# A change to a kernel

A Trainium2 kernel in Tile. Each change is traced through the code before it is run; then its result is given, and at the end why.

## The inputs

From the reference program:

~~~python
kernel_name = 'mk_pixart_seq_d1_seqx_r4_5fe24f'
~~~

The reference program's inputs, by name, type and shape:

~~~text
x: float32 [16, 256, 256]
cond_1024: float32 [16, 256]
ctx_1024: float32 [16, 256, 256]
L0_xcond_W_mod: float32 [256, 1536]
L0_xcond_b_mod: float32 [1536]
L0_xcond_W_qkv: float32 [256, 768]
L0_xcond_b_qkv: float32 [768]
L0_xcond_W_proj: float32 [256, 256]
L0_xcond_b_proj: float32 [256]
L0_xcond_W_qc: float32 [256, 256]
L0_xcond_b_qc: float32 [256]
L0_xcond_W_kvc: float32 [256, 512]
L0_xcond_b_kvc: float32 [512]
L0_xcond_W_cproj: float32 [256, 256]
L0_xcond_b_cproj: float32 [256]
L0_xcond_W_mlp1: float32 [256, 1024]
L0_xcond_b_mlp1: float32 [1024]
L0_xcond_W_mlp2: float32 [1024, 256]
L0_xcond_b_mlp2: float32 [256]
~~~

## The kernel

This version passes the check below. Parts that the changes do not touch are left out, as marked.

~~~python
from collections import defaultdict
from itertools import chain
from contextlib import ExitStack
import concourse.bass as bass
import concourse.tile as tile
from concourse import mybir
from concourse.masks import make_identity
from concourse._compat import with_exitstack
F32 = mybir.dt.float32
F32R = mybir.dt.float32r
AF = mybir.ActivationFunctionType
ALU = mybir.AluOpType
AX = mybir.AxisListType
P = 128
EPS = 1e-6
@with_exitstack
def pixart_block(
    ctx: ExitStack,
    tc: tile.TileContext,
    x, cond, ctxt,
    W_mod, b_mod, W_qkv, W_proj, b_proj, W_qc, W_kvc,
    W_cproj, b_cproj, W_mlp1, W_mlp2, b_mlp2, bias_rows,
    out,
):
    nc = tc.nc
    B, N, H = x.shape
    NH = 16
    HD = H // NH
    SCALE = HD ** -0.5
    NT = N // P
    KC = H // P
    MLP = W_mlp1.shape[1]
    NF = MLP // P
    class InOrder:
        def __init__(self, eng, on):
            self.eng, self.on = eng, on
        def __getattr__(self, op):
            f = getattr(self.eng, op)
            def issue(*a, **k):
                i = f(*a, **k)
                return tc.keep_in_program_order(i) if self.on else i
            return issue
    E_ = {'CUT': 8, 'LN': {'s': 'pool', 'c': 'pool', 'q': 'pool'}, 'ON': (1, 1, 1), 'L0': -16, 'L1': 1, 'S0': -7, 'A0': 0, 'T0': 1, 'S1': 5, 'A1': 7, 'L2': 9, 'T1': 9, 'S2': 32, 'AP': 23, 'DV': (0, 1), 'HP': (1, 0), 'BZ': {}, 'AV': {1: [(1, 2), (1, 3)], 9: [(0, 0), (0, 1)]}, 'AHEAD': (0, 0, 0, 0, 0, 2), 'TW': {(21, 6): 'cb', (23, 5): 'u0', (23, 7): 'u1', (25, 2): 'u2', (27, 3): 'u3', (27, 7): 'h2a', (28, 0): 'l2 h0p u5', (28, 2): 'h1p', (28, 4): 'h3p', (28, 7): 'u4 u6', (29, 0): 'l3d', (29, 1): 'l0', (29, 2): 'l1', (29, 7): 'h5p', (30, 1): 'u7 h6d h7p', (30, 3): 'h4p', (31, 1): 'l4 l6d', (31, 2): 'l5d x2', (31, 4): 'l7', (31, 7): 'b2'}, 'BE': 'G0 av P g0 A1 G1 G2 N1 F7 g1 S0 PF s2 G3 aT aL p2 a2 G4 x3 b3 S1 S2 T2 C r0 G5 S3 G6 S4 s3 CF x4 F8 g2 G7 S5 F9 p3 S6 G8 a3 r1 G9 F10 G10 T3 g3 b4 S7 s4 F11 S8 S9 F12 G11 p4 a4 F13 r2 S10 G12 x5', 'XP': 1, 'IL': 1, 'MF': 0, 'SH': 4, 'RAMP': 1, 'HA': 1, 'MP': 16, 'W': (7, 1, 0, 0), 'PRE': 'load z0kp silu b12 turn brow L0a z0qp L0b b4 L0d T0t hik scale lok sc1 lg L1a b5 T0h L1b T0l ld2 one0 shift b3 K0a bk hiq lc L1d lp L2a K0m loq K0h T1t K0y0p T1h K0l K0x0 bq hiv K0l0 T1l z1qp K0x1 K0l1 Q0a Q0m K1a K0y1p lov Q0h Q0l Q0x1 K1b Q0l0 bv z1kp V0a Q0l1 Q0x0 Q1a Q1b L2b Q1y0 K1x0 V0b K1l b9 Q0y0p Q0y1p Q1l', 'SL': {(-1, 0): 'L2c ld3 K1l0 K1y1', (-1, 1): 'Q1l0 T2t Q1y1 V1a T2h Q1x0 K1l1 K1x1 T2p', (-1, 2): 'wm V1b Q1x1 z2kp vone', (-1, 3): 'ga K1y0', (-1, 4): 'pb M0 Q1l1 ld4 gs L3a', (-1, 5): 'L3b L3p one1', (-1, 6): 'one2 K2a L3c K2m', (-1, 7): 'z2qp mods cb', (0, 0): 'gm lx sp0', (0, 2): 'sp1 sc2', (0, 3): 'sp3', (0, 6): 'sp2', (1, 4): 'sp4'}}
    PE = InOrder(nc.tensor, True)
    ACT, DVE, POOL, SP = (InOrder(e, True) for e in (nc.scalar, nc.vector, nc.gpsimd, nc.sync))
    const = ctx.enter_context(tc.tile_pool(name="const", bufs=1))
    work = ctx.enter_context(tc.tile_pool(name="work", bufs=2))
    dram = ctx.enter_context(tc.tile_pool(name="dram", bufs=2, space=bass.MemoryType.DRAM))
    psum = ctx.enter_context(tc.tile_pool(name="psum", bufs=2, space=bass.MemoryType.PSUM))
    LONG, SHORT = "gen", "tr"
    ps_turn = [0]
    def ps_gen(name, tag=None):
        if tag is None and ps_turn[0] is not None:
            ps_turn[0] ^= 1
            tag = (SHORT, LONG)[ps_turn[0]]
        tag = tag or SHORT
        return psum.tile([P, 512], F32, tag=tag, name=name, bufs=2)
    wz = const.tile([P, P], F32, name="wz")
    DVE.memset(wz, 0.0)
    ident = const.tile([P, P], F32, name="ident")
    make_identity(nc, ident)
    mhalf = const.tile([P, 2], F32, name="mhalf")
    POOL.memset(mhalf, -0.5)
    big = [const.tile([P, 2, 8, N], F32R, name=f"big{i}") for i in range(3)]
    vts = [const.tile([P, NT, NH, 32], F32, name=f"v{i}") for i in range(3)]
    mxs = [const.tile([P, 160], F32, name=f"mx{i}") for i in range(3)]
    for t_ in mxs:
        POOL.memset(t_, 0.0)
    wself = const.tile([P, 16, H], F32R, name="wself")
    ones = const.tile([8, N], F32, name="ones")
    DVE.memset(ones, 1.0)
    BMOD, BQKV, BQC, BKVC, BM1 = 0, 12, 18, 20, 24
    ct_ = work.tile([B, 2, H], F32, tag="qkh", name="c_sb", bufs=3)
    c_sb, th = ct_[:, 0], ct_[:, 1]
    SP.dma_start(c_sb, cond)
    X = {}
    def tok(ap, b):
        return ap[b].rearrange("(t p) h -> p t h", p=P)
    def load_x(b):
        X[b] = work.tile([P, NT, H], F32, tag="x", name=f"x_{b}", bufs=5)
        SP.dma_start(X[b], tok(x, b))
    brow = const.tile([32, P], F32, name="brow")
    def stage(w_ap, c0, name, tag="pt", bufs=5, t=None, q=SP):
        if t is None:
            t = work.tile([P, KC, H], F32, tag=tag, name=name, bufs=bufs)
        q.dma_start(t, w_ap[:, c0:c0 + H].rearrange("(k p) c -> p k c", p=P))
        return t
    def split(hi, lo, src, eng=POOL, hp=0):
        (DVE, POOL, ACT)[E_['HP'][hp]].tensor_copy(hi, src) if E_['HP'][hp] < 2 else ACT.copy(hi, src)
        eng.tensor_tensor(lo, src, hi, ALU.subtract)
    def wtile(name, c):
        return [const.tile([P, KC, c], F32R, name=f"{name}{s}") for s in ("h", "l")]
# ... lines 93 to 95 left out
    cpT = const.tile([P, 12, B], F32, name="cpT")
    bqkv = const.tile([P, 6, B], F32, name="bqkv")
    sc1 = const.tile([P, 2, 2, B], F32, name="sc1")
    bT = const.tile([P, 32], F32, name="bT")
    sT = const.tile([P, KC, B], F32, name="sT")
    cb = const.tile([P, H], F32, name="cb")
    gd = dram.tile([B, 4, H], F32, name="gd", bufs=1)
    cd = dram.tile([1, H], F32, name="cd", bufs=1)
    st = psum.tile([P, 2, 512], F32, tag="st", name="st", bufs=1)
    sp = [psum.tile([P, 512], F32, tag=f"s{r}", name=f"s{r}", bufs=1) for r in range(2)]
    spots = []
    def cols(dst, src, rhs, bias, name, pst=None):
        if pst is None:
            pst = st[:, len(spots) % 2, 2 * B * len(spots):]
# ... lines 110 to 119 left out
    def busy(n, where):
        for _ in range(n):
            PE.matmul(where[:, :P], wz, wz, start=True, stop=True)
    ts = [work.tile([P, 2, KC, H], F32, tag="pt", name=f"wf{i}", bufs=5) for i in range(3)]
    wm0, wm1, wk, wq, wv = (ts[i // 2][:, i % 2] for i in range(5))
    dummy = const.tile([P, 2], F32, name="dummy")
    def f_load():
        X[0] = work.tile([P, NT, H], F32, tag="x", name="x_0", bufs=5)
        ACT.dma_start(X[0], tok(x, 0))
        stage(W_mod, H, "", t=wm1)
        SP.dma_start(brow, bias_rows)
        stage(W_qkv, H, "", t=wk)
        stage(W_mod, 0, "", t=wm0)
        stage(W_qkv, 0, "", t=wq)
        load_x(1)
        stage(W_qkv, 2 * H, "", t=wv)
    def f_silu():
        ACT.activation(dummy, mhalf, AF.Tanh)
        ACT.activation(th, c_sb, AF.Tanh, scale=0.5)
        DVE.scalar_tensor_tensor(th, th, 1.0, c_sb, ALU.add, ALU.mult)
    def f_turn():
        pst = st[:, 1, 480:]
        for k in range(KC):
            PE.transpose(pst[:, k * B:(k + 1) * B], th[:, k * P:(k + 1) * P], ident[:B, :B])
        ACT.mul(sT.rearrange("p k b -> p (k b)"), pst[:, :KC * B], 0.5)
    def f_brow():
        pst = sp[1][:, :32]
        PE.transpose(pst[:, :32], brow, ident[:32, :32])
        ACT.copy(bT, pst[:, :32])
    def f_scale():
        cols(cpT[:, 2:4], [wm1], sT, bT[:, BMOD + 2:BMOD + 4], "scale")
    def f_sc1():
        DVE.tensor_scalar(sc1[:, 0], cpT[:, 2:4], 1.0, None, ALU.add)
    def f_shift():
        cols(cpT[:, 0:2], [wm0], sT, bT[:, BMOD:BMOD + 2], "shift")
    def f_b(i):
        w = (wq, wk, wv)[i]
        cols(bqkv[:, 2 * i:2 * i + 2], [w], cpT, bT[:, BQKV + 2 * i:BQKV + 2 * i + 2], "b" + "qkv"[i])
    def f_hi(i):
        ACT.copy((Wq, Wk, Wv)[i][0], (wq, wk, wv)[i])
    def f_lo(i):
        w = (Wq, Wk, Wv)[i]
        (POOL if i < 2 else DVE).tensor_tensor(w[1], (wq, wk, wv)[i], w[0], ALU.subtract)
    gA = []
    def f_loads_g():
        gb = work.tile([B, 2, 2, H], F32, tag="pt", name="gb", bufs=5)
        gA.extend([gb[:, 0], gb[:, 1], stage(W_mod, 2 * H, "wga", "g", 3)])
        SP.dma_start(gA[1][:, 0], b_mod[2 * H:3 * H].partition_broadcast(B))
    def f_loads_p():
        gA.append(stage(W_proj, 0, "wp_f", "g", 3))
        SP.dma_start(gA[1][:, 1], b_proj.partition_broadcast(B))
    cB = []
    def f_loads_c():
        cB.extend([const.tile([1, H], F32, name="bc"), stage(W_cproj, 0, "wcp_f", "x1", 7)])
        SP.dma_start(cB[0], b_cproj.partition_broadcast(1))
    def f_ga():
        pst = ps_gen("ps_ga")
        for k in range(KC):
            PE.matmul(pst[:B, :H], sT[:, k], gA[2][:, k], start=(k == 0), stop=(k == KC - 1))
        DVE.tensor_tensor(gA[0][:, 0], pst[:B, :H], gA[1][:, 0], ALU.add)
    def f_pb():
        pst = ps_gen("ps_pb")
        for k in range(KC):
            PE.matmul(pst[:B, :H], bqkv[:, 4 + k], gA[3][:, k], start=(k == 0), stop=(k == KC - 1))
        DVE.tensor_tensor(gA[0][:, 1], pst[:B, :H], gA[1][:, 1], ALU.add)
    def f_gs():
        POOL.tensor_tensor(gA[0][:, 1], gA[0][:, 1], gA[0][:, 0], ALU.mult)
        SP.dma_start(gd[:, 0:2], gA[0])
    def f_cb():
        pst = ps_gen("ps_cb")
        for k in range(KC):
            PE.matmul(pst[:1, :H], bT[:, BKVC + 2 + k:BKVC + 3 + k], cB[1][:, k],
                      start=(k == 0), stop=(k == KC - 1))
        DVE.tensor_tensor(cB[0], pst[:1, :H], cB[0], ALU.add)
        SP.dma_start(cd, cB[0])
    def f_loads_x():
        cB.extend([stage(W_kvc, 0, "wkc_f", "g", 3), stage(W_qc, 0, "wqc_f", "c", 2),
                   stage(W_kvc, H, "wvc_f", "x1", 7)])
    def f_split(i):
        w = (Wp, Wkc, Wqc, Wvc, Wcp)[i]
        split(w[0], w[1], (gA, cB, cB, cB, cB)[i][(3, 2, 3, 4, 1)[i]])
    wm = []
    def f_wm():
        wm.extend(stage(W_mod, c * H, f"wmod{c}", "x1", 7) for c in (3, 4))
        gm.append(stage(W_mod, 5 * H, "wmod5", "x1", 7))
        gm.append(work.tile([B, 2, H], F32, tag="x1", name="gB", bufs=7))
        SP.dma_start(gm[1][:, 0], b_mod[5 * H:6 * H].partition_broadcast(B))
        SP.dma_start(gm[1][:, 1], b_mlp2.partition_broadcast(B))
    gm = []
    def f_gm():
        w, gB = gm
        pst = ps_gen("ps_gm")
        for k in range(KC):
            PE.matmul(pst[:B, :H], sT[:, k], w[:, k], start=(k == 0), stop=(k == KC - 1))
        DVE.tensor_tensor(gB[:, 0], pst[:B, :H], gB[:, 0], ALU.add)
        POOL.tensor_tensor(gB[:, 1], gB[:, 1], gB[:, 0], ALU.mult)
        SP.dma_start(gd[:, 2:4], gB)
    def f_mods():
        cols(cpT[:, 6:10], wm, sT, bT[:, BMOD + 6:BMOD + 10], "mods", ps_gen("ps_mods"))
    def f_sc2():
        DVE.tensor_scalar(sc1[:, 1], cpT[:, 8:10], 1.0, None, ALU.add)
    class Box:
        pass
    def layernorm(src, name):
        o = Box()
        def stats():
            o.st = work.tile([P, NT, 6], F32, tag="bnst", name=f"st_{name}")
            for t in range(NT):
                DVE.bn_stats(o.st[:, t], src()[:, t])
        def rstd(power=True):
            o.mv = work.tile([P, NT, 2], F32, tag="bnmv", name=f"mv_{name}")
            for t in range(NT):
                DVE.bn_aggr(o.mv[:, t], o.st[:, t])
            o.rs = work.tile([P, NT], F32, tag="rstd", name=f"rs_{name}")
            if power:
                o.pow()
        def pow():
            POOL.tensor_scalar(o.rs, o.mv[:, :, 1], EPS, None, ALU.add)
            POOL.tensor_tensor(o.rs, o.rs, mhalf, ALU.pow)
        def apply(eng=E_['LN'].get(name[0])):
            o.xn = work.tile([P, NT, H], F32, tag="xn", name=f"xn_{name}", bufs=3)
            for t in range(NT):
                if eng == "act":
                    ACT.activation(o.xn[:, t], src()[:, t], AF.Identity, bias=o.nb[:, t:t + 1],
                                   scale=o.rs[:, t:t + 1])
                else:
                    (DVE if eng == "dve" else POOL).tensor_scalar(
                        o.xn[:, t], src()[:, t], o.mv[:, t, 0:1], o.rs[:, t:t + 1],
                        ALU.subtract, ALU.mult)
        def shift():
            o.nb = work.tile([P, NT], F32, tag="nb", name=f"nb_{name}")
            POOL.tensor_scalar(o.nb, o.mv[:, :, 0], -1.0, None, ALU.mult)
            POOL.tensor_tensor(o.nb, o.nb, o.rs, ALU.mult)
        o.steps, o.pow, o.shift = [stats, rstd, apply], pow, shift
        return o
    def whole(pieces, o):
        for i, p in enumerate(pieces):
            PE.transpose(o.ps[:, i * P:(i + 1) * P], p, ident)
    HALF = 0.53
    def after(name):
        gate = PE.nop()
        tc.add_manual_dep(gate.ins, name, mybir.DependencyInfo(
            mybir.DependencyClass.Sync, mybir.DependencyReason.DATA), reason="one bank, two halves of the array")
    def half_turns(pieces, o):
        done = []
        def half(h):
            rows = slice(64 * h, 64 * h + 64)
            for i, p in enumerate(pieces):
                if i == 0 and done:
                    after(done[0])
                ins = PE.transpose(o.ps[:, i * P + 64 * h:i * P + 64 * h + 64], p[rows], ident[rows, rows])
                if i == len(pieces) - 1:
                    done.append(ins.ins.name)
                yield HALF
        return half(0), half(1)
    def transposed(src, name, scale=None, pool=False, bias=None):
        o = Box()
        def pieces():
            o.ps = ps_gen(f"psT_{name}", SHORT)
            return [src()[:, t, f * P:(f + 1) * P] for f in range(KC) for t in range(NT)]
        def turn():
            whole(pieces(), o)
        def halves():
            return half_turns(pieces(), o)
        def evac():
            y = o.y = work.tile([P, KC, N], F32, tag="y", name=f"y_{name}", bufs=2)
            if scale is None:
                ACT.copy(y.rearrange("p k n -> p (k n)"), o.ps)
            else:
                for f in range(KC):
                    ACT.activation(y[:, f], o.ps[:, f * N:(f + 1) * N], AF.Identity, scale=scale[f],
                                   bias=bias[f] if bias else 0.0)
        def cut():
            hi = work.tile([P, KC, N], F32R, tag="xTh", name=f"xTh_{name}", bufs=5)
            lo = work.tile([P, KC, N], F32R, tag="xTl", name=f"xTl_{name}", bufs=5)
            o.xT = (hi, lo)
            POOL.tensor_copy(hi, o.y)
            POOL.tensor_tensor(lo, o.y, hi, ALU.subtract)
        def high():
            hi = work.tile([P, KC, N], F32R, tag="xTh", name=f"xTh_{name}", bufs=5)
            lo = work.tile([P, KC, N], F32R, tag="xTl", name=f"xTl_{name}", bufs=5)
            o.xT = (hi, lo)
            if scale is None:
                ACT.copy(hi.rearrange("p k n -> p (k n)"), o.ps)
            else:
                for f in range(KC):
                    ACT.activation(hi[:, f], o.ps[:, f * N:(f + 1) * N], AF.Identity, scale=scale[f])
        def low():
            hi, lo = o.xT
            if scale is None:
                DVE.tensor_tensor(lo.rearrange("p k n -> p (k n)"), o.ps,
                                  hi.rearrange("p k n -> p (k n)"), ALU.subtract)
            else:
                for f in range(KC):
                    DVE.scalar_tensor_tensor(lo[:, f], o.ps[:, f * N:(f + 1) * N], scale[f],
                                             hi[:, f], ALU.mult, ALU.subtract)
        def low_pool():
            hi, lo = o.xT
            y = work.tile([P, KC, N], F32, tag="y", name=f"y_{name}", bufs=2)
            if scale is None:
                ACT.copy(y.rearrange("p k n -> p (k n)"), o.ps)
            else:
                for f in range(KC):
                    ACT.activation(y[:, f], o.ps[:, f * N:(f + 1) * N], AF.Identity, scale=scale[f])
            POOL.tensor_tensor(lo, y, hi, ALU.subtract)
        o.parts = [turn, high, low]
        o.low_pool, o.low_dve = low_pool, low
        o.turn, o.high, o.low = turn, high, low_pool if pool else low
        o.halves, o.evac, o.cut = halves, evac, cut
        return o
    def mm3(dst, W, f, xT):
        n = 0
        for k in range(KC):
            for a, b in ((W[0], xT[0]), (W[0], xT[1]), (W[1], xT[0])):
                PE.matmul(dst, a[:, k, f * P:(f + 1) * P], b[:, k],
                          start=(n == 0), stop=(n == 3 * KC - 1))
                n += 1
    def mm3_tok(dst, xT, t, W, kn=KC, start=True, stop=True):
        n = 0
        for k in range(kn):
            for a, b in ((xT[0], W[0]), (xT[0], W[1]), (xT[1], W[0])):
                PE.matmul(dst, a[:, k, t * P:(t + 1) * P], b[:, k],
                          start=(start and n == 0), stop=(stop and n == 3 * kn - 1))
                n += 1
    def lane(o, half):
        rows = slice(half * 64, half * 64 + 64)
        if half:
# ... lines 347 to 363 left out
    def lane0(x):
        if x:
            x.ps, x.fresh = ps_gen(f"ps_{x.name}", LONG), True
        return lane(x, 0) if x else iter(())
    def lane1(y):
        return lane(y, 1) if y else iter(())
    def take(it, n):
        for _ in range(n):
            yield next(it, 1)
    def beside(a, b):
        ab, at = [chain(*a), chain(*b)], [0, 0]
        while min(at) < 1e9:
            i = at[1] < at[0]
            at[i] += next(ab[i], 1e9)
    def to_stack(W, src, bias, dst, which, name):
        o = Box()
        lo_row = (2, 1)[which]
        o.W, o.src, o.tok, o.name = W, src, False, name
        def first():
            o.ps = ps_gen(f"ps_{name}", LONG)
            mm3(o.ps[:, 0:N], W, 0, src.xT)
        def third():
            mm3(o.ps[:, N:], W, 1, src.xT)
        def second():
            third()
            high()
        def high():
            o.hi = work.tile([P, KC, N], F32R, tag="qkh", name=f"h_{name}", bufs=3)
            for f in range(KC):
                ACT.activation(o.hi[:, f], o.ps[:, f * N:(f + 1) * N], AF.Identity, bias=bias[f])
        def low():
            o.lo = work.tile([P, KC, N], F32R, tag="qkl", name=f"l_{name}", bufs=3)
            for f in range(KC):
                DVE.scalar_tensor_tensor(o.lo[:, f], o.ps[:, f * N:(f + 1) * N], bias[f], o.hi[:, f],
                                         ALU.add, ALU.subtract)
        def low_pool():
            o.lo = work.tile([P, KC, N], F32R, tag="qkl", name=f"l_{name}", bufs=3)
            y = work.tile([P, KC, N], F32, tag="A", name=f"y_{name}", bufs=1)
            for f in range(KC):
                ACT.activation(y[:, f], o.ps[:, f * N:(f + 1) * N], AF.Identity, bias=bias[f])
            POOL.tensor_tensor(o.lo, y, o.hi, ALU.subtract)
        def send(f, part, q=SP):
            row = f * 64 + ((0, 3 - lo_row)[part] if part < 2 else lo_row)
            q.dma_start(dst[row:row + 4 * HD - 3:4].bitcast(F32), (o.hi if part < 2 else o.lo)[:, f].bitcast(F32))
        def send_all():
            for part in range(3):
                for f in range(KC):
                    send(f, part)
# ... lines 412 to 419 left out
        return o
    def to_v(W, src, vt, name):
        o = Box()
        o.W, o.src, o.tok, o.name = W, src, True, f"v_{name}"
        def first():
            o.ps = ps_gen(f"psv_{name}", SHORT)
            mm3_tok(o.ps[:, 0:H], src.xT, 0, W)
        def second():
            mm3_tok(o.ps[:, H:], src.xT, 1, W)
            keep()
        def keep():
            ACT.copy(vt[:, :, :, 0:HD], o.ps.rearrange("p (t h i) -> p t h i", t=NT, h=NH))
# ... lines 432 to 435 left out
    G = {}
    X2d = dram.tile([B, N, H], F32, name="x2d", bufs=1)
    def load(u):
        if u.kind == "s":
            load_x(u.b)
        elif u.kind == "m":
            mlp_load(u.b)
        else:
            u.ct = work.tile([P, NT, H], F32, tag="c", name=f"c_{u.b}")
            SP.dma_start(u.ct, tok(ctxt, u.b))
    def bc_t(ap):
        return ap.unsqueeze(1).to_broadcast([P, NT, H])
    def build_pre(u):
        b = u.b
        u.mx = mxs[u.n % 3]
        if u.kind == "s":
            ln = layernorm(lambda: X[b], f"s{b}")
            u.ln = [ln]
            T = transposed(lambda: ln.xn, f"s{b}", [sc1[:, 0, f, b:b + 1] for f in range(KC)])
# ... lines 455 to 458 left out
        else:
            lc = layernorm(lambda: u.ct, f"c{b}")
            lx = layernorm(lambda: X1[b], f"q{b}")
            u.ln = [lc, lx]
            Tc = transposed(lambda: lc.xn, f"c{b}", pool=True)
            Tx = transposed(lambda: lx.xn, f"q{b}", pool=True)
            u.T = [Tc, Tx]
            u.K = to_stack(Wkc, Tc, [bT[:, BKVC + f:BKVC + f + 1] for f in range(KC)], u.k, 1, f"kc{b}")
            u.Q = to_stack(Wqc, Tx, [bT[:, BQC + f:BQC + f + 1] for f in range(KC)], u.q, 0, f"qc{b}")
            u.V = to_v(Wvc, Tc, u.v, f"c{b}")
    def build_post(u):
        b, name = u.b, f"{u.kind}{u.b}"
        W = Wp if u.kind == "s" else Wcp
        o = Box()
        def begin():
            if u.kind == "c":
                return
            G[b] = work.tile([P, 2, H], F32, tag="g", name=f"g_{b}", bufs=3)
            SP.dma_start(G[b].rearrange("p a h -> p (a h)"),
                         gd[b, 0:2].rearrange("a h -> (a h)").partition_broadcast(P))
        def gate():
            if u.kind == "c":
                return
            o.xg = work.tile([P, NT, H], F32, tag="x1", name=f"xg_{b}", bufs=7)
            POOL.tensor_tensor(o.xg, X[b], bc_t(G[b][:, 1]), ALU.add)
        def pieces(hf):
            o.ps = ps_gen(f"psA{hf}_{name}", SHORT)
            return [u.oT[hf][:, r, t * P:(t + 1) * P] for t in range(NT) for r in range(2)]
        def turn(hf):
            whole(pieces(hf), o)
        def halves(hf):
            return half_turns(pieces(hf), o)
        def norm(hf):
            if hf == 0:
                o.A = work.tile([P, NT, H], F32, tag="A", name=f"A_{name}", bufs=1)
            pv = o.ps.rearrange("p (x h c) -> p x h c", x=4, h=4)
            rc = work.tile([P, 4, 4, 1], F32, tag="rc", name=f"rc{hf}_{name}")
            DVE.reciprocal(rc, pv[:, :, :, HD:HD + 1])
            A = o.A.rearrange("p t (r f) -> p (t r) f", r=2)[:, :, 64 * hf:64 * hf + 64]
            DVE.tensor_tensor(A.rearrange("p x (h i) -> p x h i", h=4),
                              pv[:, :, :, 0:HD], rc.to_broadcast([P, 4, 4, HD]), ALU.mult)
        aT = transposed(lambda: o.A, f"a{name}", pool=True)
        def proj(half):
            if half == 0:
                o.ps = ps_gen(f"psP_{name}")
            for t in range(NT):
                for k in range(KC):
                    for a, b in (((1, 0),) if half else ((0, 0), (0, 1))):
                        PE.matmul(o.ps[:, t * H:(t + 1) * H], aT.xT[a][:, k, t * P:(t + 1) * P], W[b][:, k],
                                  start=(half == t == k == b == 0), stop=(half == 1 and t == NT - 1 and k == KC - 1),
                                  skip_group_check=True)
        def end():
            t1 = work.tile([P, NT, H], F32, tag="t1", name=f"t1_{name}")
            o.t1 = t1
            ACT.copy(t1.rearrange("p t h -> p (t h)"), o.ps)
        def add():
            t1 = o.t1
            if u.kind == "s":
                POOL.tensor_tensor(t1, t1, bc_t(G[b][:, 0]), ALU.mult)
                X1[b] = o.xg
                POOL.tensor_tensor(X1[b], o.xg, t1, ALU.add)
            else:
                POOL.tensor_tensor(t1, t1, X1[b], ALU.add)
                o.out = t1
        def store():
            if u.kind == "c":
                SP.dma_start(tok(X2d, b), o.out)
        def finish():
            o.out = work.tile([P, NT, H], F32, tag="t1", name=f"t1_{name}")
            DVE.tensor_tensor(o.out.rearrange("p t h -> p (t h)"), o.ps,
                              X1[b].rearrange("p t h -> p (t h)"), ALU.add)
            store()
        o.finish = finish
        o.W, o.src, o.tok, o.name = W, aT, True, f"P_{name}"
        o.aT, o.begin, o.gate, o.turn, o.norm, o.proj, o.end, o.add, o.store = aT, begin, gate, turn, norm, proj, end, add, store
        u.post, o.halves, o.n = o, halves, u.n
    def heads(g):
        return [(par, 2 * g + j) for j in range(2) for par in range(2)]
    turn_of_s = [0]
    def side(home, r):
        return home[r] if isinstance(home, (list, tuple)) else home[:, r]
    def s_tile(u, g, par, t, bank=None, home=sp):
        alone = bank is None
        if alone:
# ... lines 543 to 545 left out
        for j in range(2):
            PE.matmul(side(home, bank)[:, j * N:(j + 1) * N],
                      u.q[par * 64:par * 64 + 63, 2 * g + j, t * P:(t + 1) * P],
                      u.k[par * 64:par * 64 + 63, 2 * g + j, :], start=True, stop=True)
            if j == 0:
                yield 1
        mx = u.mx[:, 128 * (g // 2):128 * (g // 2) + 16].rearrange("p (r a t) -> p r a t", r=2, a=4)
        a = slice(2 * (g % 2), 2 * (g % 2) + 2)
        if alone or apart:
            DVE.tensor_reduce(mx[:, par, a, t], side(home, bank).rearrange("p (j n) -> p j n", j=2),
                              AX.X, ALU.max)
        elif bank == 1:
            DVE.tensor_reduce(mx[:, :, a, t], home.rearrange("p r (j n) -> p r j n", j=2),
                              AX.X, ALU.max)
        yield 1
    def m_part(u, hf):
        u.pm = ps_gen(f"psm_{u.n}_{hf}", SHORT)
        PE.transpose(u.pm[:, :P], u.mx[:, 32 * hf:32 * hf + P], ident)
        m_send(u, hf)
    def m_halves(u, hf):
        o = Box()
        o.ps = u.pm = ps_gen(f"psm_{u.n}_{hf}", SHORT)
        return half_turns([u.mx[:, 32 * hf:32 * hf + P]], o)
    def m_send(u, hf):
        m = work.tile([P, P], F32R, tag="m", name=f"m_{u.n}_{hf}", bufs=1)
        at = 96 * hf
        ACT.mul(m[at:at + 16], u.pm[at:at + 16, :P], -1.0)
        SP.dma_start(u.q[63:128:64, 4 * hf:4 * hf + 4, :].bitcast(F32), m[at:at + 16].bitcast(F32))
    def t_part(u, pair, par, st):
        for c in range(NT):
            PE.matmul(side(st, par)[:, c * N:(c + 1) * N],
                      u.k[par * 64:par * 64 + 64, pair, c * P:(c + 1) * P],
                      u.q[par * 64:par * 64 + 64, pair, :], start=True, stop=True)
            if c == 0:
                yield 1
        yield 1
    def exp(u, pair, st):
        u.pt[pair] = work.tile([P, 2, NT, N], F32, tag="pt", name=f"pt_{u.n}_{pair}", bufs=5)
        if isinstance(st, list):
            for r in range(2):
                ACT.activation(u.pt[pair][:, r].rearrange("p c n -> p (c n)"), st[r], AF.Exp, scale=SCALE)
            return
        ACT.activation(u.pt[pair].rearrange("p r c n -> p (r c n)"), st.rearrange("p r n -> p (r n)"),
                       AF.Exp, scale=SCALE)
    later = []
    def exps():
        for f in later:
            f()
        later.clear()
    def in_turn(*pieces):
        for _ in range(2):
            for f in pieces:
                next(f)
    def av_part(u, g):
        if g % 2 == 0:
            u.po = ps_gen(f"o_{u.n}_{g}", SHORT).rearrange("p (g n) -> p g n", g=2)
        for c in range(NT):
            for h in range(4):
                par, pair = g % 2, g // 2 * 4 + h
                PE.matmul(u.po[h * 32:(h + 1) * 32, g % 2], u.v[:, c, par * 8 + pair], u.pt[pair][:, par, c],
                          start=(c == 0), stop=(c == NT - 1), tile_position=(0, h * 32))
        if g % 2 == 1:
            oT = work.tile([P, 2, N], F32, tag="oT", name=f"oT_{u.n}_{g}")
            last = u.n == nu - 1 and g == 3
            (DVE.tensor_copy if last else ACT.copy)(oT.rearrange("p g n -> p (g n)"),
                                                    u.po.rearrange("p g n -> p (g n)"))
            u.oT.append(oT)
    seq = [("s", b) for b in range(5)]
    for b in range(B):
        if b + 5 < B:
            seq.append(("s", b + 5))
        seq.append(("c", b))
    units = []
    for n, (kind, b) in enumerate(seq):
        u = Box()
        u.n, u.kind, u.b = n, kind, b
        u.qk, u.v = big[n % 3], vts[n % 3]
        u.q, u.k = u.qk[:, 0], u.qk[:, 1]
        u.oT, u.pt = [], {}
        units.append(u)
    nu = len(units)
    M = {}
    def mlp_load(b):
        m = M[b] = M.get(b) or Box()
        if not hasattr(m, "h"):
            m.h, m.hT, m.kept = {}, {}, []
        m.xt = work.tile([P, NT, H], F32, tag="x" if b > 1 else "c", name=f"x2_{b}", bufs=5 if b > 1 else 2)
        SP.dma_start(m.xt, tok(X2d, b))
        m.ln = layernorm(lambda: m.xt, f"m{b}")
    def mlp_bias(b):
        POOL.tensor_tensor(M[b].xt, M[b].xt, bc_t(cb), ALU.add)
    def mlp_stats(b, power=False):
        M[b].ln.steps[0]()
        M[b].ln.steps[1](power)
    def mlp_apply(b):
        M[b].ln.steps[2]("dve")
    def mlp_gates(b):
        m = M[b]
        m.g = work.tile([P, 2, H], F32, tag="g", name=f"gm_{b}", bufs=3)
        SP.dma_start(m.g.rearrange("p a h -> p (a h)"),
                     gd[b, 2:4].rearrange("a h -> (a h)").partition_broadcast(P))
    def mlp_residual(b):
        m = M[b]
        m.xg = work.tile([P, NT, H], F32, tag="x1", name=f"xmg_{b}", bufs=7)
        DVE.tensor_tensor(m.xg, m.xt, bc_t(m.g[:, 1]), ALU.add)
    def mlp_T(b):
        m = M[b]
        pst = ps_gen(f"psT_m{b}", SHORT)
        for f in range(KC):
            for t in range(NT):
                PE.transpose(pst[:, f * N + t * P:f * N + (t + 1) * P],
                             m.ln.xn[:, t, f * P:(f + 1) * P], ident)
        y = work.tile([P, KC, N], F32, tag="y", name=f"xTf_m{b}", bufs=2)
        hi, lo = (Wkc, Wqc)[b % 2]
        for f in range(KC):
            DVE.tensor_scalar(y[:, f], pst[:, f * N:(f + 1) * N], sc1[:, 1, f, b:b + 1],
                              cpT[:, 6 + f, b:b + 1], ALU.mult, ALU.add)
        if b in E_['DV']:
            DVE.tensor_copy(hi, y)
# ... lines 665 to 670 left out
    TURN = 6
    def mlp_turn(b):
        m = M[b]
        m.z = work.tile([P, 4, KC, NT * 32], F32, tag="xn", name=f"z_{b}", bufs=3)
        m.y = work.tile([P, 4, KC, NT * 32], F32, tag="y", name=f"yT_{b}", bufs=2)
        for t in range(NT):
            DVE.transpose(m.z[:, :, :, 32 * t:32 * t + 32].rearrange("p j k c -> p k j c"),
                          m.ln.xn[:, t].rearrange("p (k c j) -> p k j c", k=KC, j=4))
        for a in range(4):
            SP.dma_start(m.y[:, a].rearrange("p k c -> p (k c)"),
                         m.z[32 * a:32 * a + 32].rearrange("r j k c -> r j (k c)"))
    def mlp_turned(b):
        m = M[b]
        hi, lo = m.xT = (Wkc, Wqc)[b % 2]
        for f in range(KC):
            DVE.tensor_scalar(m.z[:, :, f], m.y[:, :, f], sc1[:, 1, f, b:b + 1],
                              cpT[:, 6 + f, b:b + 1], ALU.mult, ALU.add)
        y = m.z.rearrange("p a k c -> p k a c")
        hi, lo = [w.rearrange("p k (a c) -> p k a c", a=4) for w in (hi, lo)]
        DVE.tensor_copy(hi, y)
        DVE.tensor_tensor(lo, y, hi, ALU.subtract)
    NCH = NF // 2
    def mlp_first(b, c):
        ph = ps_gen(f"ph_{b}_{c}", LONG).rearrange("p (j n) -> p j n", j=2)
        for j in range(2):
            mm3(ph[:, j], W1, 2 * c + j, M[b].xT)
        M[b].h[c] = ph
    def to_hidden(b, c, src, park):
        o = Box()
        o.W, o.src, o.tok, o.name = [w[:, :, c * 2 * P:(c + 1) * 2 * P] for w in W1], src, False, f"h_{b}_{c}"
        def keep():
            kept = park() if callable(park) else park
            for j in range(2):
                f = BM1 + 2 * c + j
                ACT.activation(kept[:, j], o.ps[:, j * N:(j + 1) * N], AF.Identity, bias=bT[:, f:f + 1])
            M[b].h[c] = kept
            M[b].kept.append(c)
# ... lines 708 to 710 left out
    def ahead_of_mlp(n, b):
        u = Box()
        u.n, u.kind, u.b = n, "m", b
        m = M[b] = M.get(b) or Box()
        if not hasattr(m, "h"):
            m.h, m.hT, m.kept = {}, {}, []
        return u
    def mlp_gelu(b, c):
# ... lines 719 to 722 left out
        hf, hh, hl = [work.tile([P, 2, N], t, tag=tag, name=f"{n}_{b}_{c}", bufs=bufs)
# ... lines 724 to 737 left out
    def mlp_second(b, c):
# ... lines 739 to 742 left out
        done = c == NCH - 1
        if done:
            t1 = work.tile([P, NT, H], F32, tag="t1", name=f"mt_{b}")
            y = work.tile([P, NT, H], F32, tag="x1", name=f"y_{b}", bufs=7)
# ... lines 747 to 764 left out
    def tail_word(w):
# ... lines 766 to 772 left out
        if c == "u":
            if j < 4:
                wf[j] = stage(W_mlp1, j * H, f"w1_{j}", "x")
            else:
                wf[j] = work.tile([P, 2, H], F32, tag="x", name=f"w2_{j}", bufs=5)
# ... lines 778 to 787 left out
    at = defaultdict(list)
    u0, u1 = units[:2]
    def one_rows(i):
        for par in range(2):
            SP.dma_start(big[i][par * 64 + 63:par * 64 + 64, 1].bitcast(F32), ones)
# ... lines 793 to 839 left out
    for i in range(5):
        word[f"sp{i}"] = lambda i=i: f_split(i)
    word["vone"] = lambda: [POOL.memset(v[:, :, :, HD:], 1.0) for v in vts]
    for n, f in (("load", f_load), ("silu", f_silu), ("turn", f_turn), ("brow", f_brow),
                 ("scale", f_scale), ("sc1", f_sc1), ("shift", f_shift),
                 ("lg", f_loads_g), ("lp", f_loads_p), ("lc", f_loads_c), ("lx", f_loads_x),
                 ("ga", f_ga), ("pb", f_pb), ("gs", f_gs), ("cb", f_cb),
                 ("wm", f_wm), ("mods", f_mods), ("sc2", f_sc2), ("gm", f_gm)):
        word[n] = f
    for i in range(3):
        for n, f in (("b", f_b), ("hi", f_hi), ("lo", f_lo)):
            word[n + "qkv"[i]] = lambda f=f, i=i: f(i)
    for w in E_['PRE'].split():
        word[w]()
    for p, ws in E_['SL'].items():
        at[p] += [word[w] for w in ws.split()]
    ACT.on, POOL.on, SP.on = E_['ON']
    tail = []
    for i in range(3):
        b = i if i < 2 else 0
        u = ahead_of_mlp(nu + i, b)
        u.T, u.ln = [], []
        if i < 2:
            u.ln = [layernorm(lambda b=b: M[b].xt, f"m{b}")]
            u.T = [transposed(lambda u=u: u.ln[0].xn, f"m{b}", [sc1[:, 1, f, b:b + 1] for f in range(KC)],
                              bias=[cpT[:, 6 + f, b:b + 1] for f in range(KC)])]
            M[b].src = u.T[0]
        places = (("g", 3), ("g", 3), ("x1", 7)), (("x1", 7), 0, 1), (None,)
        def park(i, c):
            tag = places[i][c]
            if isinstance(tag, tuple):
                return lambda: work.tile([P, 2, N], F32, tag=tag[0], name=f"hk_{i}_{c}", bufs=tag[1])
            return tag if tag is None else vts[2].rearrange("p t (a h) i -> p t a (h i)", a=2)[:, tag]
        u.K = to_hidden(b, 0 if i < 2 else 3, M[b].src, park(i, 0))
        if i < 2:
            u.Q, u.V = to_hidden(b, 1, M[b].src, park(i, 1)), to_hidden(b, 2, M[b].src, park(i, 2))
        tail.append(u)
    def unit(n):
        return units[n] if 0 <= n < nu else None
    def later_unit(n):
        return tail[n - nu] if nu <= n < nu + len(tail) else unit(n)
    def visit(n, k, home=sp):
        v, e = unit(n + 1), k
        s = t = none
        if v:
            s = [s_tile(v, e // 2, par, e % 2, par, home) for par in range(2)]
        if n >= 0:
            bank = sp if n == nu - 1 and k % 2 else st
            t = [t_part(units[n], k, par, bank) for par in range(2)]
            later.append(lambda: exp(units[n], k, bank))
        return s, t
    none = (), ()
    PLAN = [
        ("kh", "s t m1", "m1 t s", "m1s kH E o1 add gate kl"),
        ("c1", "s t Q12", "t P2 s P10", "L1 ld kL E"),
        ("", "s t T pe A1 V3", "s t Q4 T A1 Q1", "hadd E L2 Te Tc c2"),
        ("", "s t V9", "Q1 t s Q6", "E n1"),
        ("qh store", "s t", "s t qH", "E L3 o0 ql qL"),
        ("", "t s a E m0 K6", "t s V4 a m0 V2", "ae ac m0s e5 lc s1"),
        ("", "s t K1 A0 K5 U E", "V2 t s V4 U A0", "begin e6 Vk Ue s6"),
        ("", "s t P12", "K2 t s K1 K9", "E n0 Uc s7 e7"),
    ]
    lanes = {}
    def beat(n, k):
        if n < 0:
            s, t = visit(n, k, (st, sp)[k % 2])
            beside([s[0]], [s[1]])
            return
        cur, prev, nxt = unit(n), unit(n - 1), unit(n + 1)
        q2, q3, q4 = (v if v and v.n >= m else None
                      for v, m in zip(map(later_unit, (n + 2, n + 3, n + 4)), (1, 2, 3)))
        p1, p2, p3 = (v and v.post for v in map(unit, (n - 1, n - 2, n - 3)))
        whole_p = prev and prev.n == nu - 2
        if p2 and p2.n > nu - 3:
            p2 = None
        if p3 and p3.n > nu - 4:
            p3 = None
        lc = q4 if q4 and q4.kind == "c" else None
        ls = q4 if q4 and q4.kind in ("s", "m") and q4.ln else None
        lx = q3 if q3 and q3.kind == "c" else None
        late = lx and lx.b in (0, B - 2, B - 1)
        early = lc if lc and lc.b not in (0, B - 2, B - 1) else None
        c5 = unit(n + 5)
        ln = lambda v, i: lambda *a: v.ln[i].steps
        def attention(v, hf):
            if v:
                av_part(v, 2 * hf)
                av_part(v, 2 * hf + 1)
        on = lambda v, f: f if v else lambda: None
        T1 = lx and (lx.T[1],)
        do = {
            "E": exps, "o1": lambda: attention(prev, 1), "o0": lambda: attention(cur, 0),
            "kh": on(q2, lambda: q2.K.high()), "kl": on(q2, lambda: q2.K.low()),
            "kH": on(q2, lambda: q2.K.send_high()), "kL": on(q2, lambda: q2.K.send_low()),
            "qh": on(q2 and hasattr(q2, "Q"), lambda: q2.Q.high()), "ql": on(q2 and hasattr(q2, "Q"), lambda: q2.Q.low()),
            "qH": on(q2 and hasattr(q2, "Q"), lambda: q2.Q.send_high()), "qL": on(q2 and hasattr(q2, "Q"), lambda: q2.Q.send_low()),
            "Vk": on(q2 and hasattr(q2, "V"), lambda: q2.V.keep()),
            "m1s": lambda: m_send(cur, 1), "m0s": on(nxt, lambda: m_send(nxt, 0)),
            "Te": on(q3 and q3.T, lambda: q3.T[0].evac()), "Tc": on(q3 and q3.T, lambda: q3.T[0].cut()),
            "Ue": on(lx, lambda: lx.T[1].evac()), "Uc": on(lx, lambda: lx.T[1].cut()),
            "ae": on(p1, lambda: p1.aT.evac()), "ac": on(p1, lambda: p1.aT.cut()),
            "n1": on(p1, lambda: p1.norm(1)), "n0": lambda: cur.post.norm(0),
            "pe": on(p2, lambda: p2.end()), "hadd": on(p2 and (p2.n == nu - 3), lambda: (p2.add(), p2.store())),
            "add": on(p3, lambda: p3.add()), "gate": on(p1, lambda: p1.gate()),
            "store": on(p3, lambda: p3.store()), "begin": lambda: cur.post.begin(),
            "ld": on(ls and n > 0, lambda: load(ls)),
            "lc": on(c5 and c5.kind == "c", lambda: load(c5)),
            "c1": on(lc, lambda: lc.ln[0].steps[0]()),
            "c2": on(lc or ls and ls.kind == "m", lambda: [f() for f in lc.ln[0].steps[1:]] if lc else mlp_bias(ls.b)),
            "s1": on(ls, lambda: ls.ln[0].steps[0]()),
            "s6": on(ls, lambda: ls.ln[0].steps[1]()),
            "s7": on(ls, lambda: ls.ln[0].steps[2]()),
            "e5": on(early, lambda: early.ln[1].steps[0]()),
            "e6": on(early, lambda: early.ln[1].steps[1]()),
            "e7": on(early, lambda: early.ln[1].steps[2]()),
            "L1": on(late, lambda: lx.ln[1].steps[0]()), "L2": on(late, lambda: (lx.ln[1].steps[1](), lx.ln[1].shift())),
            "L3": on(late, lambda: lx.ln[1].steps[2]("act")),
        }
        turn = {
            "m1": lambda: m_halves(cur, 1), "m0": on(nxt, lambda: m_halves(nxt, 0)),
            "T": on(q3 and q3.T, lambda: q3.T[0].halves()),
            "U": on(lx, lambda: lx.T[1].halves()),
            "A1": on(p1, lambda: p1.halves(1)), "A0": lambda: cur.post.halves(0),
            "a": on(p1, lambda: p1.aT.halves()),
        }
        on_x = {"Q": (q2, "Q"), "V": (q2, "V"), "K": (q3, "K"), "P": (None if whole_p else p1, None)}
        on_y = {"Q": (q2, "Q"), "V": (q2, "V"), "K": (q3, "K"), "P": (p2, None)}
        def piece(word, i, visits, made):
            c, num = word[0], word[1:]
            if word in visits:
                yield from visits[word][i]
            elif word in do:
                do[word]()
            elif c in on_x and num:
                v, f = (on_x, on_y)[i][c]
                if v and (f is None or hasattr(v, f)):
                    key = (v if f is None else getattr(v, f)), i
                    if key not in lanes:
                        lanes[key] = (lane0, lane1)[i](key[0])
                    yield from take(lanes[key], int(num))
                else:
                    yield from [1] * int(num)
            else:
                if word not in made:
                    made[word] = turn[word]() or none
                yield from made[word][i]
        before, x, y, then = PLAN[k]
        for w in before.split():
            do[w]()
        home = sp
        s, t = visit(n, k, home)
        made = {}
        xs, ys = ([piece(w, i, {"s": s, "t": t}, made) for w in (x, y)[i].split()] for i in range(2))
        beside(xs, ys)
        for w in then.split():
            do[w]()
    ps_turn[0] = None
    for n in range(-1, nu):
        ACT.on = E_['ON'][0] or n >= nu - 1
        for k in range(8):
            beat(n, k)
            for f in at[n, k]:
                f()
            for w in E_['TW'].get((n, k), "").split():
                tail_word(w)
    last, o, q = units[-1], units[-1].post, units[-2].post
    chunks = [(b, c) for b in range(B) for c in range(NCH)]
    M[0].h[3] = tail[2].K.ps.rearrange("p (j n) -> p j n", j=2)
    for b in range(2):
        M[b].xT = M[b].src.xT
    done = {
        "av": lambda: (av_part(last, 2), av_part(last, 3)), "P": lambda: (q.proj(0), q.proj(1)), "PF": q.finish,
        "A1": lambda: o.turn(1), "N1": lambda: o.norm(1), "aT": o.aT.turn, "aL": lambda: (o.aT.high(), o.aT.low_dve()),
        "C": lambda: (o.proj(0), o.proj(1)), "CF": o.finish,
    }
    ACT.on = True
    for w in E_['BE'].split():
        done[w]() if w in done else tail_word(w)
    for i, (b, c) in list(enumerate(chunks))[12:]:
        ACT.on = i < E_['AP']
        by_dma = [d if d < B and d >= TURN else None for d in range(b + 1, b + 4)]
# ... lines 1021 to 1054 left out
_P = 'L0_xcond_'
_INS = ['x', 'cond_1024', 'ctx_1024'] + [_P + n for n in (
    'W_mod', 'b_mod', 'W_qkv', 'W_proj', 'b_proj', 'W_qc', 'W_kvc',
    'W_cproj', 'b_cproj', 'W_mlp1', 'W_mlp2', 'b_mlp2')] + ['bias_rows']
_OUTS = [((16, 256, 256), 'float32')]
def _layout(inputs):
    import numpy as _np
    def heads_inner(a):
        s = a.shape
        return a.reshape(s[:-1] + (s[-1] // 128, 8, 16)).swapaxes(-1, -2).reshape(s)
# ... lines 1065 to 1072 left out
def kernel(**inputs):
# ... lines 1074 to 1080 left out
    for name, a in _layout(inputs).items():
        arrays[f"in_{name}_dram"] = a
        args.append(nc.dram_tensor(f"in_{name}_dram", a.shape, _mybir.dt.from_np(a.dtype), kind="ExternalInput").ap())
    for i, (shape, dtype) in enumerate(_OUTS):
        dt = _mybir.dt.from_np(_np.dtype(dtype))
        args.append(nc.dram_tensor(f"out_{i}_dram", shape, dt, kind="ExternalOutput").ap())
# ... lines 1087 to 1091 left out
~~~

## The check

Each version is built for the chip and then run in the instruction-level simulator with its race detector on. The run must end, and the outputs must be finite and agree with the reference within bounds. A version can fail by a data race, a semaphore race, a deadlock, NaN or inf, wrong values, a read of memory that it has not written, or a refusal by the build. The simulator fills memory that was never written with NaN and refuses most reads of bytes that still belong to an earlier tile. Tile gives a tile its slot at its first write; tiles of one tag take their slots in the order in which the code first writes them, while other ready work may be reordered; a deadlock over slots is found when the kernel is built.

## Change 1, to the kernel above

~~~diff
--- before.py
+++ after.py
@@ -197,7 +197,17 @@
                    stage(W_kvc, H, "wvc_f", "x1", 7)])
     def f_split(i):
         w = (Wp, Wkc, Wqc, Wvc, Wcp)[i]
-        split(w[0], w[1], (gA, cB, cB, cB, cB)[i][(3, 2, 3, 4, 1)[i]])
+        if i in (0, 4):
+            f_rows(i // 4)
+        split(w[0], w[1], turned[i] if i in turned else cB[(0, 2, 3, 4)[i]])
+    turned = {}
+    def f_rows(i):
+        w_ap = (W_proj, W_cproj)[i]
+        t = turned[4 * i] = work.tile([P, KC, H], F32, tag="x1", name=f"wrow{i}", bufs=7)
+        src = w_ap.rearrange("(a k g r) c -> k g a r c", a=2, k=2, g=2)
+        for k in range(KC):
+            for g in range(2):
+                SP.dma_start(t[64 * g:64 * g + 64, k], src[k, g])
     wm = []
     def f_wm():
         wm.extend(stage(W_mod, c * H, f"wmod{c}", "x1", 7) for c in (3, 4))
@@ -491,12 +501,11 @@
         def norm(hf):
             if hf == 0:
                 o.A = work.tile([P, NT, H], F32, tag="A", name=f"A_{name}", bufs=1)
-            pv = o.ps.rearrange("p (x h c) -> p x h c", x=4, h=4)
-            rc = work.tile([P, 4, 4, 1], F32, tag="rc", name=f"rc{hf}_{name}")
+            pv = o.ps.rearrange("p (t g c) -> p t g c", t=NT, g=8)
+            rc = work.tile([P, NT, 8, 1], F32, tag="rc", name=f"rc{hf}_{name}")
             DVE.reciprocal(rc, pv[:, :, :, HD:HD + 1])
-            A = o.A.rearrange("p t (r f) -> p (t r) f", r=2)[:, :, 64 * hf:64 * hf + 64]
-            DVE.tensor_tensor(A.rearrange("p x (h i) -> p x h i", h=4),
-                              pv[:, :, :, 0:HD], rc.to_broadcast([P, 4, 4, HD]), ALU.mult)
+            A = o.A[:, :, P * hf:P * hf + P].rearrange("p t (g i) -> p t g i", g=8)
+            DVE.tensor_tensor(A, pv[:, :, :, 0:HD], rc.to_broadcast([P, NT, 8, HD]), ALU.mult)
         aT = transposed(lambda: o.A, f"a{name}", pool=True)
         def proj(half):
             if half == 0:
@@ -596,20 +605,35 @@
         for _ in range(2):
             for f in pieces:
                 next(f)
-    def av_part(u, g):
-        if g % 2 == 0:
-            u.po = ps_gen(f"o_{u.n}_{g}", SHORT).rearrange("p (g n) -> p g n", g=2)
-        for c in range(NT):
-            for h in range(4):
-                par, pair = g % 2, g // 2 * 4 + h
-                PE.matmul(u.po[h * 32:(h + 1) * 32, g % 2], u.v[:, c, par * 8 + pair], u.pt[pair][:, par, c],
-                          start=(c == 0), stop=(c == NT - 1), tile_position=(0, h * 32))
-        if g % 2 == 1:
-            oT = work.tile([P, 2, N], F32, tag="oT", name=f"oT_{u.n}_{g}")
-            last = u.n == nu - 1 and g == 3
-            (DVE.tensor_copy if last else ACT.copy)(oT.rearrange("p g n -> p (g n)"),
-                                                    u.po.rearrange("p g n -> p (g n)"))
-            u.oT.append(oT)
+    def av_halves(u, i):
+        po = ps_gen(f"o_{u.n}_{i}", SHORT)
+        done = []
+        def half(hf):
+            rows = slice(64 * hf, 64 * hf + 64)
+            if hf:
+                after(done[0])
+            for c in range(NT):
+                for j in range(4):
+                    par, pair = j // 2, 2 * i + j % 2
+                    ins = PE.matmul(po[32 * j:32 * j + 32, :N], u.v[rows, c, par * 8 + pair], u.pt[pair][rows, par, c],
+                                    start=(hf == c == 0), stop=(hf == 1 and c == NT - 1),
+                                    tile_position=(64 * hf, 32 * j), skip_group_check=True)
+                    if c == NT - 1 and j == 3:
+                        done.append(ins.ins.name)
+                    yield OCOST
+        u.po[i] = po
+        return half(0), half(1)
+    def av_keep(u, i):
+        if i % 2 == 0:
+            u.oT.append(work.tile([P, 2, N], F32, tag="oT", name=f"oT_{u.n}_{i}"))
+        last = u.n == nu - 1 and i == 3
+        (DVE.tensor_copy if last else ACT.copy)(u.oT[i // 2][:, i % 2], u.po[i][:, :N])
+    def av_all(u, i):
+        for h in av_halves(u, i):
+            for _ in h:
+                pass
+        av_keep(u, i)
+    OCOST = 0.91
     seq = [("s", b) for b in range(5)]
     for b in range(B):
         if b + 5 < B:
@@ -621,7 +645,7 @@
         u.n, u.kind, u.b = n, kind, b
         u.qk, u.v = big[n % 3], vts[n % 3]
         u.q, u.k = u.qk[:, 0], u.qk[:, 1]
-        u.oT, u.pt = [], {}
+        u.oT, u.pt, u.po = [], {}, {}
         units.append(u)
     nu = len(units)
     M = {}
@@ -890,14 +914,14 @@
         return s, t
     none = (), ()
     PLAN = [
-        ("kh", "s t m1", "m1 t s", "m1s kH E o1 add gate kl"),
-        ("c1", "s t Q12", "t P2 s P10", "L1 ld kL E"),
-        ("", "s t T pe A1 V3", "s t Q4 T A1 Q1", "hadd E L2 Te Tc c2"),
-        ("", "s t V9", "Q1 t s Q6", "E n1"),
-        ("qh store", "s t", "s t qH", "E L3 o0 ql qL"),
-        ("", "t s a E m0 K6", "t s V4 a m0 V2", "ae ac m0s e5 lc s1"),
-        ("", "s t K1 A0 K5 U E", "V2 t s V4 U A0", "begin e6 Vk Ue s6"),
-        ("", "s t P12", "K2 t s K1 K9", "E n0 Uc s7 e7"),
+        ("kh", "s t m1", "m1 t s", "m1s kH E add gate kl"),
+        ("c1", "s t O3 Q6", "t P2 s P7 O3", "L1 ld kL E k3"),
+        ("", "s t Q6 T pe A1 V3", "s t P3 T A1", "hadd E L2 Te Tc c2"),
+        ("", "s O0 t V9", "Q5 t s Q7 O0", "E n1 k0"),
+        ("qh store", "s t a", "s t V3 qH a", "E L3 ql ae ac qL"),
+        ("", "s O1 t E m0 K6", "t s V4 m0 V2 O1", "m0s k1 e5 lc s1"),
+        ("", "s t A0 K6 U E", "s t V3 U A0", "begin e6 Vk Ue s6"),
+        ("", "s t O2 P12", "K2 t s K1 K9 O2", "E n0 Uc s7 e7 k2"),
     ]
     lanes = {}
     def beat(n, k):
@@ -921,14 +945,10 @@
         early = lc if lc and lc.b not in (0, B - 2, B - 1) else None
         c5 = unit(n + 5)
         ln = lambda v, i: lambda *a: v.ln[i].steps
-        def attention(v, hf):
-            if v:
-                av_part(v, 2 * hf)
-                av_part(v, 2 * hf + 1)
         on = lambda v, f: f if v else lambda: None
         T1 = lx and (lx.T[1],)
         do = {
-            "E": exps, "o1": lambda: attention(prev, 1), "o0": lambda: attention(cur, 0),
+            "E": exps, "k3": on(prev, lambda: av_keep(prev, 3)), **{f"k{i}": lambda i=i: av_keep(cur, i) for i in range(3)},
             "kh": on(q2, lambda: q2.K.high()), "kl": on(q2, lambda: q2.K.low()),
             "kH": on(q2, lambda: q2.K.send_high()), "kL": on(q2, lambda: q2.K.send_low()),
             "qh": on(q2 and hasattr(q2, "Q"), lambda: q2.Q.high()), "ql": on(q2 and hasattr(q2, "Q"), lambda: q2.Q.low()),
@@ -961,6 +981,7 @@
             "U": on(lx, lambda: lx.T[1].halves()),
             "A1": on(p1, lambda: p1.halves(1)), "A0": lambda: cur.post.halves(0),
             "a": on(p1, lambda: p1.aT.halves()),
+            "O3": on(prev, lambda: av_halves(prev, 3)), **{f"O{i}": lambda i=i: av_halves(cur, i) for i in range(3)},
         }
         on_x = {"Q": (q2, "Q"), "V": (q2, "V"), "K": (q3, "K"), "P": (None if whole_p else p1, None)}
         on_y = {"Q": (q2, "Q"), "V": (q2, "V"), "K": (q3, "K"), "P": (p2, None)}
@@ -1008,7 +1029,7 @@
     for b in range(2):
         M[b].xT = M[b].src.xT
     done = {
-        "av": lambda: (av_part(last, 2), av_part(last, 3)), "P": lambda: (q.proj(0), q.proj(1)), "PF": q.finish,
+        "av": lambda: av_all(last, 3), "P": lambda: (q.proj(0), q.proj(1)), "PF": q.finish,
         "A1": lambda: o.turn(1), "N1": lambda: o.norm(1), "aT": o.aT.turn, "aL": lambda: (o.aT.high(), o.aT.low_dve()),
         "C": lambda: (o.proj(0), o.proj(1)), "CF": o.finish,
     }
~~~

### Trace

1. The diff, hunk by hunk.
- `f_split`/`f_rows`: new tiles `wrow0`, `wrow1` (tag "x1", bufs 7, [128,2,256]), four DMAs each of 64 permuted rows. They now feed the splits of `Wp` and `Wcp`.
- `norm`: PSUM view (t=2, g=8, c=32), `rc` [P,2,8,1], `A` columns 128·hf to 128·hf+128.
- `av_halves`, `av_keep`, `av_all` replace `av_part`. One SHORT PSUM tile per i=0..3, and two row halves accumulate into it with `after` between them. `oT` is filled in two copies.
- `u.po` dict.
- `PLAN`: new words O0..O3 and k0..k3. `a`, `ae`, `ac` move to beat 4, and lane counts are redistributed.
- `do`/`turn`: new entries. `"av"` becomes `av_all(last, 3)`.

2. Does the weight permutation match the new column order? In `av_halves`, partition group j holds head `par*8+pair` with par=j//2, pair=2i+j%2. `oT[hf][:, r]` is i=2hf+r. `pieces` orders (t, r), so PSUM column = t·256 + r·128 + j·32 + c and g = 4r+j. The new A column is 128hf + 64r + 32par + 16jj + d, with jj=j%2. The old A column was 128par + 64hf + 16h + d, with h=2r+jj, that is 128par + 64hf + 32r + 16jj + d, which is the weight row. The rearrange `(a k g r)` gives row = 128a + 64k + 32g + r', r' in 0..31. `src[k, g]` is [a, r', c] and lands on partition 64g + 32a + r' of chunk k. With a=par, k=hf, g=r, r'=16jj+d the two agree. Check: i=3, j=2, d=0 is head 14, old row 224. New column 128+64+32=224, k=1, g=1, a=1 gives row 128+64+32=224. Check i=1, j=2: head 10, row 160; new k=0, partition 96 reads g=1, a=1: 128+32=160. Correct. The DMA has source [2,32,256] and destination [64,256]; the send in `m_send` already pairs differing ranks, and the element counts here are equal at 16384.

3. Index `cB[(0, 2, 3, 4)[i]]` is evaluated only for i=1..3, giving 2, 3, 4 as before. `f_pb` and `f_cb` keep the unpermuted `gA[3]` and `cB[1]`, matching unpermuted biases.

4. Accumulation bits. `start=(hf == c == 0)` is set once per j, each j on its own quadrant. The Trainium skill, "PSUM — Partial Sum Buffer", states that a start clears bits per bank and quadrant, so the four groups are independent. Three further matmuls per quadrant add. It also forbids simultaneous writes from different row tiles into one bank; `after(done[0])` gates half 1 on the last matmul of half 0. Operands: `u.v[rows]` and `pt[rows]` start at partition 64·hf, output at 32j, equal to `tile_position`.

5. Is `done[0]` filled when half 1 starts in `beside`? Half 0 costs 8×0.91=7.28; `done` is filled at its eighth step, taken at x-time start+6.37. s and t cost 2 each.
- Beat 1: x starts O3 at 4, eighth step at 10.37. y reaches O3 at 2+2+2+7=13.
- Beat 3: x starts O0 at 2, eighth at 8.37; y reaches it at 16.
- Beat 5: 8.37 against about 10.5.
- Beat 7: 10.37 against 16.
These assume unit costs from `lane`, whose body is left out. For turns: beat 4 `a` half 0 fills `done` at 4+1.59, y arrives at 7. Beat 2 `T` at 10+1.59 on x while y reaches T at 7: y calls first. `made[word][1]` then starts half 1 with `done` empty, and `if i == 0 and done` skips the gate. Continuing: y runs T half 1 over 7 to 9.12 and appends its name; x starts half 0 at 10, finds `done` filled, and gates on it. Same for A1: y at 9.12 to 11.24, fourth step at 10.71; x at 12.12. Closed by the symmetric `done`.

6. Are the exps issued before use? O0 in beat 3 needs pairs 0, 1, exped in beats 0, 1. O1 (beat 5) needs 2, 3; O2 (beat 7) needs 4, 5; O3 (next beat 1) needs 6, 7. All precede. "pt" has 5 slots: in beat 3 live are 0, 1, 2 and 3 at E; beat 5: 2, 3, 4, 5; beat 7: 4..7; next beat 1: 6, 7, 0, 1. At most four plus one.

7. SHORT tag, two slots, in program order.
- Beat 1: po3, freed by k3.
- Beat 2: y allocates T at 7 and A1's tile at 9.12; both slots are taken. T is freed by `Te` after the lanes, A1 by `n1` in beat 3. `V3` on x calls `lane0`, which takes LONG. Fine.
- Beat 3: po0 takes T's slot; `n1`, `k0` free both.
- Beat 4: `a`, freed by `ae`.
- Beat 5: po1, m0; both freed in the beat.
- Beat 6: A0 (until `n0` in beat 7), U (until `Ue`).
- Beat 7: po2 beside A0. Beat 0: m1.
Setup words such as `ga`, `pb`, `cb` and `gm` write and read their `ps_gen` tile within the word. No cycle appears here.

8. `o.ps` aliasing in the post box. `pieces(hf)` sets `o.ps`, and `lane0` sets `x.ps` on the same object. For p1: A1 in beat 2, n1 in beat 3, P lane0 in beat 7. For p2: `pe` in beat 2 reads `o.ps` after y's P3 at 4..7; x reaches `pe` near 12. All 12 y steps (2+7+3) precede it.

9. LONG tag, two slots. Beat 7 allocates P (live until `pe`, beat 2). K is allocated in beat 5 and lives until `kl` in beat 0. V is allocated in beat 2, until `Vk` in beat 6. Q is allocated in beat 1, until `ql` in beat 4. Beat 1: P, Q. Beat 2: V3 follows `pe`. Beat 5: K after Q is freed. Unchanged in shape.

10. Lane order x before y. Q: x does 6 in beat 1, 6 in beat 2, y all 12 in beat 3, `qH` in beat 4. V: x 3 in beat 2, 9 in beat 3; y 3+6+3=12, `Vk` after. K: x 6+6, y 2+1+9 in beat 7. Every y half now starts after its x half is complete. Is `qh` before `qH`? Yes, in `before` of beat 4.

11. `oT` tag, 2 slots. oT[0] is written beats 3, 5, read by A0 in beat 6; oT[1] is written beat 7 and next beat 1, read by A1 in beat 2. For the last unit, k2 runs in beat 7 and `av_all(last, 3)` completes oT[1] before `A1`. `a` in beat 4 follows `n1`; tag "A" is released before `n0` in beat 7.

12. Tag "x1", 7 slots. Before: wcp_f (until sp4 at (1,4)), wmod3, wmod4, wmod5, gB, wvc_f, then xg from (1,0). New: wmod3/4 die at (-1,7); wcp_f now dies at `cb`, (-1,7). At (0,0): wmod5, gB, wvc_f, wrow0. wrow1 at (1,4) lives only through its split, while wcp_f no longer lasts there. Pressure is no higher. `Wp` is first read in (1,7), after sp0; `Wcp` much later.

13. In-order engines. `av_keep` on ACT follows both halves in program order; the gate nop waits only on an earlier PE matmul. No backward wait.

14. Weighing. No certain fault was found. The riskiest new access is half 1 accumulating into half 0's bank from another row tile, closed by `after(done[0])`. Residual risk: a `po` matmul from one row half runs beside other banks only, and the unseen `lane` costs decide step 5. The forecast is a pass.

Verdict before the run: it passes the check (chance of passing: 77 in 100).

### Result

The version passed the check. It also gave the right result on a Trainium2 chip.

## Why change 1 passed

A near version deadlocked:

~~~text
DeadlockException: Deadlock detected!
Tile psT_as0_1121 (needed by I-1122, InstMatmult from kernel.py::40) is waiting for a slot of tag 'tr' of pool 'psum' (bufs=2); all of that tag's slots are held by o_1_1_1102, psm_2_0_1113.
If the tiles on a line above must be live at the same time, raise bufs= for their tag or give some of them another tag.
  line 1108, in kernel: with _tile.TileContext(nc, schedule_with_timeline_sim=True) as tc:
~~~

From that version to this one:

~~~diff
--- before.py
+++ after.py
@@ -919,7 +919,7 @@
         ("", "s t Q6 T pe A1 V3", "s t P3 T A1", "hadd E L2 Te Tc c2"),
         ("", "s O0 t V9", "Q5 t s Q7 O0", "E n1 k0"),
-        ("qh store", "s t", "s t qH", "E L3 ql qL"),
-        ("", "t s O1 a E m0 K6", "t s V4 m0 V4 O1 a", "ae ac m0s e5 lc s1 k1"),
-        ("", "s t K1 A0 K5 U E", "V2 t s V2 U A0", "begin e6 Vk Ue s6"),
+        ("qh store", "s t a", "s t V3 qH a", "E L3 ql ae ac qL"),
+        ("", "s O1 t E m0 K6", "t s V4 m0 V2 O1", "m0s k1 e5 lc s1"),
+        ("", "s t A0 K6 U E", "s t V3 U A0", "begin e6 Vk Ue s6"),
         ("", "s t O2 P12", "K2 t s K1 K9 O2", "E n0 Uc s7 e7 k2"),
     ]
~~~

The tightest place is PSUM tag "tr" (SHORT): `ps_gen` gives it `bufs=2`, and `av_halves` now holds a slot from its first matmul until `av_keep`. The rule comes from the code and the message: with PE and ACT kept in program order by `InOrder`, a beat may hold two SHORT tiles at once.

The near version put three in beat 5: `O1`, `m0` and `a`. The message names them: `psT_as0_1121` waits while `o_1_1_1102` and `psm_2_0_1113` hold both slots. Neither can be freed. In `"ae ac m0s e5 lc s1 k1"`, the ACT readers `m0s` and `k1` stand behind `ae`, which reads the waiting tile. On PE, `"t s O1 a E m0 K6"` also puts half 0 of `m0` behind `a`. Tile found this while building, so no program existed.

This version moves `a` and `ae` to beat 4, `("qh store", "s t a", "s t V3 qH a", "E L3 ql ae ac qL")`, where `n1` and `k0` have already freed both slots. Beat 5 keeps only `O1` and `m0`, freed by `"m0s k1"`. Beats 2, 3, 6 and 7 hold two tiles each.

The two row halves writing one bank are separated by `after(done[0])`; the version without it was not run.

The trace in hindsight. Step 7 decided it: its per-beat count of SHORT tiles never exceeds two, and beat 5 is where the near version deadlocked. Step 14 ranked the row-tile bank hazard first and did not name this slot count as a main risk.

Steps 5, 8 and 10 rested on unit costs and 12 steps for `lane`, which is left out; step 7 did not see `cols`, `tail_word` or the definitions of setup words such as `T2t`, `T2h`, `V1a` and `V1b`, so that setup words read their `ps_gen` tile within the word is shown for `ga`, `pb`, `cb` and `gm`, not for all; steps 2 and 3 did not see `_layout`. The pass settles that `done[0]` was filled in time and that no slot cycle arises. The correct values, also on the chip, settle the row permutation of step 2.

To carry over. When a schedule change makes a PSUM tile live from a lane word until a copy after the lanes, count per beat the tiles of that tag against `bufs`. Check that no reader that frees a slot stands, on an in-order engine, behind an instruction that needs the waiting tile.
